# A change to a kernel

A Trainium2 kernel in raw Bass. Each change is traced through the code before it is run; then its result is given, and at the end why.

## The inputs

From the reference program:

~~~python
kernel_name = 'mk_seq_postln_d2_jaxref_r8_2f73bf'
~~~

The reference program's inputs, by name, type and shape:

~~~text
L0_attn_x: float32 [4, 1024, 128]
L0_attn_w_qkv: float32 [128, 384]
L0_attn_b_qkv: float32 [384]
L0_attn_w_proj: float32 [128, 128]
L0_attn_b_proj: float32 [128]
L0_ffn_Wr: float32 [128, 8]
L0_ffn_br: float32 [8]
L0_ffn_W1: float32 [8, 128, 512]
L0_ffn_b1: float32 [8, 512]
L0_ffn_W2: float32 [8, 512, 128]
L0_ffn_b2: float32 [8, 128]
L1_attn_Wq: float32 [128, 128]
L1_attn_bq: float32 [128]
L1_attn_Wk: float32 [128, 128]
L1_attn_bk: float32 [128]
L1_attn_Wv: float32 [128, 128]
L1_attn_bv: float32 [128]
L1_attn_Wo: float32 [128, 128]
L1_attn_bo: float32 [128]
L1_ffn_router_w: float32 [32, 128]
L1_ffn_router_bias: float32 [32]
L1_ffn_gate_w: float32 [32, 128, 128]
L1_ffn_up_w: float32 [32, 128, 128]
L1_ffn_down_w: float32 [32, 128, 128]
L1_ffn_sgate_w: float32 [512, 128]
L1_ffn_sup_w: float32 [512, 128]
L1_ffn_sdown_w: float32 [128, 512]
~~~

## The kernel

This version passes the check below. Parts that the changes do not touch are left out, as marked.

~~~python
import numpy as np
from collections import deque, namedtuple
from contextlib import ExitStack
import concourse.bass as bass
from concourse import mybir
fp32 = mybir.dt.float32
bf16 = mybir.dt.bfloat16
i32 = mybir.dt.int32
u32 = mybir.dt.uint32
ALU = mybir.AluOpType
ACT = mybir.ActivationFunctionType
AX = mybir.AxisListType
P = 128
BATCH, SEQ, C = 4, 1024, 128
N = BATCH * SEQ
TILES = N // P
TB = SEQ // P
HALF = 512
HEADS, HD = 16, 8
EPS = 1e-5
STEPS_A = 4
E0, H0, K0 = 8, 512, 2
CAP = int(np.ceil(1.2 * N / E0))
SLOTS0 = -(-CAP // P) * P
SLOT_TILES = E0 * SLOTS0 // P
E1, H1, K1 = 32, 128, 4
TILES1 = N * K1 // P + E1
REGION = N + P
ROWS1 = E1 * REGION + E1 * P
HS = H1 * K1
PLACE_AT, GATE_AT, WIDE = C, C + 1, C + 2
OUT_OF_RANGE = 1.0e6
GH = 4
# ... lines 34 to 42 left out
class Order:
    def __init__(self, engine, sem, base=0):
        self.engine, self.sem, self.base, self.count = engine, sem, base, 0
    def done(self, instruction):
        self.count += 1
        instruction.then_inc(self.sem, 1)
        self.engine.wait_ge(self.sem, self.base + self.count)
class Later:
    def __init__(self, engine, sem, count=0):
        self.engine, self.sem, self.count = engine, sem, count
    def mark(self, instruction):
        self.count += 1
        instruction.then_inc(self.sem, 1)
    def ready(self):
        self.engine.wait_ge(self.sem, self.count)
def repeat(engine, times):
    def run(body):
        body(0)
        with engine.Fori(1, times) as i:
            body(i)
    return run
# ... lines 64 to 69 stand in the diff
    def sb(self, name, shape, dt=fp32):
        return self.ctx.enter_context(self.nc.sbuf_tensor(name, shape, dt))
    def sem(self, name):
        taken = self.ctx.enter_context(self.nc.semaphore(name))
        self.sems.append(taken)
        return taken
def tiles(i, n=TB):
    return bass.ds(i * n, n)
def stage_setup(nc, G, I):
    with ExitStack() as ctx:
        M = Mem(nc, ctx)
        filled, shaped = M.sem("filled"), M.sem("shaped")
        G.spent = M.sems
        with nc.Block() as block:
            @block.gpsimd
            def _(pool):
# ... lines 86 to 92 left out
                pool.iota(G.place_of1[:], pattern=[[1, K1], [P * K1, TILES]], base=0, channel_multiplier=K1,
# ... lines 94 to 104 left out
                pool.iota(G.place_in_tile[:], pattern=[[1, K0]], base=0, channel_multiplier=K0,
# ... lines 106 to 112 left out
def emit_clear(engine, dst, value, cleared):
    rows, width = dst.shape
    each = rows // P
    return engine.dma_start(dst.rearrange("(p s) c -> p s c", s=each),
# ... lines 117 to 139 left out
def stage_linear_attention(nc, G, I):
    NORMED = 0
    KV = 2 * C
    OUT = C + HEADS
    PER_BANK = HALF // OUT
    with ExitStack() as ctx:
        M = Mem(nc, ctx)
        w_qkv, w_proj = M.sb("wqkv_sb", [P, 3 * C]), M.sb("wproj_sb", [P, C])
        bq, bkv, bproj = M.sb("bq_sb", [P, 1]), M.sb("bkv_sb", [P, KV]), M.sb("bproj_sb", [P, C])
        w_r, b_r = M.sb("wr_sb", [P, E0]), M.sb("br_sb", [P, E0])
# ... lines 150 to 168 left out
        y_done, y_taken = M.sem("y_done"), M.sem("y_taken")
# ... lines 170 to 183 left out
        with nc.Block() as block:
            @block.sync
            def _(sp):
# ... lines 187 to 194 left out
                sp.dma_start(b_r[:], I["br"].to_broadcast([P, E0])).then_inc(weights, 16)
# ... lines 196 to 198 left out
                def load_xT(i):
                    sp.wait_ge(kv_done, i * 4)
                    sp.dma_start(xT[:], I["xT"][:, bass.ds(i * SEQ, SEQ)]).then_inc(xT_here, 16)
# ... lines 202 to 214 left out
            def _(pe):
# ... lines 216 to 253 left out
                def back(i, before, more):
                    pe.wait_ge(heads_done, i * 2 + 2)
                    pe.wait_ge(qT_done, i * 2 + 2)
                    for t in range(TB):
                        at = (t % PER_BANK) * OUT
# ... lines 259 to 265 left out
                    for t in range(TB):
# ... lines 267 to 270 left out
                        if t % 4 == 3:
                            mm.then_inc(y_done, 1)
# ... lines 273 to 292 left out
            def _(act):
# ... lines 294 to 303 left out
                def back(i, before, more):
                    if more:
                        front(i + 1)
                    for c in range(2):
                        act.wait_ge(attT_psum, i * 2 + c + 1)
                        wait_past(act, y_done, i * 2)
# ... lines 310 to 329 left out
            def _(dve):
# ... lines 331 to 360 left out
                def last(i):
                    dve.wait_ge(logits_psum, i + 1)
                    dve.tensor_tensor(G.logits0[:, tiles(i), :],
                                      B[7][:, 0:TB * E0].rearrange("p (t e) -> p t e", e=E0),
                                      b_r[:, None, :].to_broadcast([P, TB, E0]), ALU.add).then_inc(logits_done, 1)
                def back(i, before, more):
# ... lines 367 to 383 left out
                    for c in range(2):
                        dve.wait_ge(y_done, i * 2 + c + 1)
# ... lines 386 to 402 left out
class Router:
    def __init__(self, M, G, experts, chosen, name):
        self.E, self.K, self.G = experts, chosen, G
        self.cols = TILES * experts
        self.prob = M.sb(name + "_prob", [P, TILES, experts])
        self.top = M.sb(name + "_top", [P, TILES, 8])
        self.top_at = M.sb(name + "_top_at", [P, TILES, 8], u32)
        self.top_at_f = M.sb(name + "_top_at_f", [P, TILES, chosen], bf16)
        self.total = M.sb(name + "_total", [P, TILES])
        self.onehot = M.sb(name + "_onehot", [P, chosen, TILES, experts], bf16)
        self.member = M.sb(name + "_member", [P, TILES, experts], bf16)
        self.mask = M.sb(name + "_mask", [P, TILES, experts], bf16)
        self.position = M.sb(name + "_position", [P, TILES, experts])
        self.by_expert = M.sb(name + "_by_expert", [P, experts, TILES])
        self.scanned = M.sb(name + "_scanned", [P, experts, TILES])
        self.goes_on = M.sb(name + "_goes_on", [P, experts, TILES])
        self.picked = M.sb(name + "_picked", [P, TILES, experts])
        self.row = M.sb(name + "_row", [P, TILES])
        self.vec, self.exp_in, self.exp_out = M.sem(name + "_vec"), M.sem(name + "_exp_in"), M.sem(name + "_exp_out")
        self.to_count, self.counted = M.sem(name + "_to_count"), M.sem(name + "_counted")
# ... lines 423 to 476 left out
def stage_route0(nc, G, I):
    BITS = 30
    with ExitStack() as ctx:
        M = Mem(nc, ctx)
# ... lines 481 to 486 left out
        count, tried, spread = M.sb("count", [P, 3]), M.sb("tried", [P, 3]), M.sb("spread", [P, E0])
# ... lines 488 to 507 left out
        with nc.Block() as block:
            @block.sync
            def _(sp):
                sp.dma_start(same_expert[:], I["c_same_expert"]).then_inc(loaded, 16)
                sp.dma_start(first_of[:], I["c_first_of"]).then_inc(loaded, 16)
                sp.dma_start(R.goes_on[:].rearrange("p e t -> p (e t)"),
                             I["c_goes_on"][:, 0:E0 * TILES].to_broadcast([P, E0 * TILES])).then_inc(loaded, 16)
# ... lines 515 to 522 left out
            def _(pe):
# ... lines 524 to 529 left out
                with pe.Fori(0, BITS // 2) as i:
                    pe.wait_ge(cnt_in, i + 1)
                    pe.matmul(B[1][:, 0:3], same_expert[:], count[:], start=True, stop=True).then_inc(cnt_out, 1)
                pe.wait_ge(found_done, 1)
                pe.matmul(B[1][:, 0:E0], G.ones[:], spread[:], start=True, stop=True).then_inc(limit_psum, 1)
# ... lines 535 to 539 left out
                for k in range(K0):
                    for half in range(HALVES):
                        pe.wait_ge(lanes_done, k * HALVES + half + 1)
                        for t in range(half * each, (half + 1) * each):
                            mm = pe.matmul(B[7][:, 0:2 * SLOT_TILES], in_lane[:, k, t, :],
                                           whose[:, k, t].rearrange("p x s -> p (x s)"),
                                           start=(k == 0 and t == 0), stop=(k == K0 - 1 and t == TILES - 1))
                mm.then_inc(owner_psum, 1)
            @block.vector
            def _(dve):
# ... lines 550 to 562 left out
                with dve.Fori(0, BITS // 2) as i:
                    inner = Order(dve, vec_loop, i * 4)
                    for j in range(3):
                        last = dve.tensor_scalar(compared[:, j], gateT[:], tried[:, j:j + 1], None, ALU.is_ge, ALU.add,
                                                 accum_out=count[:, j:j + 1])
# ... lines 568 to 576 left out
                    assert inner.count == 4
                dve.tensor_scalar(spread[:], first_of[:], found[:], None, ALU.mult).then_inc(found_done, 1)
                dve.wait_ge(limit_psum, 1)
                order.done(dve.tensor_copy(limit[:], B[1][:, 0:E0]))
# ... lines 581 to 584 left out
                order.done(dve.tensor_reduce(room[:], B[4][:, 0:R.cols].rearrange("p (t e) -> p e t", e=E0), AX.X, ALU.add))
# ... lines 586 to 590 left out
                order.done(dve.tensor_scalar(limit[:], G.iota_e[:, 0:E0], float(SLOTS0), OUT_OF_RANGE, ALU.mult, ALU.add))
# ... lines 592 to 594 left out
                for k in range(K0):
# ... lines 596 to 604 left out
                for k in range(K0):
# ... lines 606 to 615 left out
                order.done(dve.tensor_scalar(owner[:], B[7][:, 0:SLOT_TILES], float(K0 * P), float(-K0 * P), ALU.mult, ALU.add))
# ... lines 617 to 619 left out
                order.done(dve.tensor_copy(G.place0[:], empty[:]))
                order.done(dve.tensor_scalar(owner[:], owner[:], 0.0, None, ALU.max))
                order.done(dve.tensor_copy(owner_u[:], owner[:]))
                order.done(dve.tensor_scalar(G.token0[:], owner_u[:], 1, None, ALU.logical_shift_right))
def stage_experts0(nc, G, I, S):
    HC = H0 // P
    ST = SLOTS0 // P
    FIRST = min(SLOTS0, HALF)
    PARTS = ((0, FIRST), (FIRST, SLOTS0))
    RING = 3
    with ExitStack() as ctx:
        M = Mem(nc, ctx)
        two, ring = range(2), range(RING)
        w1 = [M.sb(f"w1_{u}", [P, H0]) for u in two]
        w2 = [M.sb(f"w2_{u}", [P, HC, C]) for u in two]
        b1 = [M.sb(f"b1_{u}", [P, HC]) for u in two]
        b2 = [M.sb(f"b2_{u}", [P, C]) for u in two]
        rows = [M.sb(f"rows_{v}", [P, ST, C]) for v in ring]
        xT = [M.sb(f"exT_{u}", [P, SLOTS0]) for u in two]
# ... lines 639 to 645 stand in the diff
        with nc.Block() as block:
# ... lines 647 to 673 stand in the diff
                    u = e % 2
                    if e >= 2:
                        sp.wait_ge(y_psum, e - 1)
                    sp.dma_start(w1[u][:], I["W1"][e]).then_inc(w_here[u], 16)
                    sp.dma_start(w2[u][:], I["W2"][e]).then_inc(w_here[u], 16)
                    sp.dma_start(b1[u][:], I["b1"][e]).then_inc(w_here[u], 16)
                    if e >= 2:
                        sp.wait_ge(y_done, e - 1)
                    sp.dma_start(b2[u][:], I["b2"][e:e + 1, :].to_broadcast([P, C])).then_inc(w_here[u], 16)
                    if e == 1:
                        emit_chain_weights(sp, S, I)
# ... lines 685 to 691 stand in the diff
                        c, at = divmod(s * P, HALF)
                        mm = pe.transpose(B[c][:, at:at + P], rows[e % RING][:, s, :], G.ident[:])
                    mm.then_inc(xT_psum, 1)
                turn(0)
                for e in range(E0):
                    u = e % 2
                    pe.wait_ge(xT_done, e + 1)
# ... lines 699 to 709 left out
                    if e + 1 < E0:
                        turn(e + 1)
                    if e:
                        pe.wait_ge(y_done, e)
                    for s in range(ST):
                        n, at = divmod(s * C, HALF)
                        for c in range(HC):
                            if s == 0:
                                pe.wait_ge(h_done, e * HC + c + 1)
                            mm = pe.matmul(B[6 + n][:, at:at + C], hT[:, c, s * P:(s + 1) * P], w2[u][:, c, :],
                                           start=(c == 0 and at == 0), stop=(c == HC - 1), skip_group_check=True)
                    mm.then_inc(y_psum, 1)
            @block.scalar
            def _(act):
# ... lines 724 to 729 left out
                for e in range(E0):
# ... lines 731 to 739 left out
                        last.then_inc(h_done, 1)
                    if e + 1 < E0:
                        copy(e + 1)
            @block.vector
            def _(dve):
                for e in range(E0):
                    u = e % 2
# ... lines 747 to 753 stand in the diff
                                                 b2[u][:, None, :].to_broadcast([P, k, C]), ALU.add)
                    last.then_inc(y_done, 1)
LOAD_PARTS = 4
def emit_combine_load(sp, b, got, here, expert_out, choices):
    rows, part = SEQ * choices, SEQ * choices // LOAD_PARTS
    for q in range(LOAD_PARTS):
        t = slice(q * TB // LOAD_PARTS, (q + 1) * TB // LOAD_PARTS)
        sp.dma_start(got[:, t].rearrange("p t k c -> p t (k c)"),
                     expert_out[bass.ds(b * rows + q * part, part), :]
                     .rearrange("(t p k) c -> p t (k c)", p=P, k=choices)).then_inc(here, 16)
def emit_product(engine, b, got, gate, k):
    return engine.tensor_tensor(got[:, :, k, :], got[:, :, k, :], gate[:, tiles(b), k:k + 1].to_broadcast([P, TB, C]), ALU.mult)
# ... lines 766 to 781 left out
BUFS = 3
EVEN = 1.0
PRING = 3
class Step:
    def __init__(self, n, buf, used):
        self.n, self.buf, self.used = n, buf, used
    def next(self, by=1):
# ... lines 789 to 791 left out
def emit_load_alibi(sp, G, I, s):
    sp.dma_start(G.ka[s.buf][ALIBI_AT:ALIBI_AT + 6].rearrange("r h n -> r (h n)"), I["c_alibi"][s.n]).then_inc(G.here[s.buf], 16)
def emit_load(sp, G, I, s):
    def sl(store):
        return store[bass.ds(s.n, 1)] if not isinstance(s.n, int) else store[s.n:s.n + 1]
    q = sl(G.q_steps)
    k = sl(G.k_steps)
    for j in range(3):
        sp.dma_start(G.qa[s.buf][j * HD * 3:(j + 1) * HD * 3].rearrange("r h n -> r (h n)"),
                     q.rearrange("o i (d h) n -> (o d) i (h n)", d=HD)).then_inc(G.here[s.buf], 16)
    sp.dma_start(G.ka[s.buf][0:PROD].rearrange("r h n -> r (h n)"),
                 k.rearrange("o j (d h) n -> (o j d) (h n)", d=HD)[:, None, :].to_broadcast([3 * HD, 3, GH * SEQ])
                 ).then_inc(G.here[s.buf], 16)
def schedule(first, more, more2):
# ... lines 806 to 811 left out
    for k in range(K):
# ... lines 813 to 819 left out
        slots.append(slot)
    return slots
def step_plan():
    def flags(n):
        return n == 0, n + 1 < STEPS, n + 2 < STEPS
    count = lambda n: sum(map(len, schedule(*flags(n))))
    base = [len(MAX_UNITS) + EARLY]
    for n in range(STEPS):
        base.append(base[-1] + count(n))
    return flags, base
def run_steps(engine, body):
# ... lines 831 to 836 left out
Finish = namedtuple("Finish", "turn_att proj moments scale each turn_new logits softmax exp choose count place pick scatter paced")
LATER = Finish(turn_att=(12, 13), proj=(15, 16), moments=(18, 24), scale=26, each=2, turn_new=(28, 30), logits=32,
               softmax=(34, 35), exp=36, choose=(38, 45), count=45, place=(47, 49), pick=(50, 60), scatter=52, paced=4)
AT_ONCE = Finish(turn_att=(4, 5), proj=(7, 8), moments=(10, 12), scale=14, each=4, turn_new=(15, 16), logits=18,
                 softmax=(20, 20), exp=21, choose=(22, 27), count=27, place=(29, 30), pick=(31, 42), scatter=32, paced=2)
FINISH = {0: LATER, 1: LATER, 2: AT_ONCE}
QKV_UNITS = [("turn_x", 0), ("turn_x", 1), ("q", 0), ("k", 0), ("q", 1), ("k", 1), ("v", 0), ("v", 1)]
FINISH_UNITS = [("turn_att", 0), ("turn_att", 1), ("proj", 0), ("proj", 1), ("turn_new", 0), ("turn_new", 1),
                ("logits", 0), ("count", 0)]
QKV_AT, SCALE_AT, PARTS_AT, REST_AT = 4, 1, (11, 12, 14, 15), (12, 13, 15, 16)
BIAS_AT, COMBINE_AT, MOMENTS_AT, NORM_AT = 3, 21, (25, 30), 31
def side_units():
    at = {}
    for b in range(BATCH):
        if b + 1 < BATCH:
            for n, (kind, c) in enumerate(QKV_UNITS):
                at[b * BATCH_SLOTS + QKV_AT + n] = kind, b + 1, c
        if b:
            f, base = FINISH[b - 1], b * BATCH_SLOTS
            for kind, slots in (("turn_att", f.turn_att), ("proj", f.proj), ("turn_new", f.turn_new),
                                ("logits", (f.logits,)), ("count", (f.count,))):
                for c, r in enumerate(slots):
                    assert base + r not in at
# ... lines 860 to 874 left out
class Chain:
    def __init__(self, M, G):
        self.G, self.bank = G, G.bank[7]
        self.w_q, self.w_k, self.w_v, self.w_o = [M.sb(f"w{x}_sb", [P, C]) for x in "qkvo"]
        self.b_q, self.b_k = M.sb("bq1_sb", [P, 1]), M.sb("bk1_sb", [P, 1])
        self.b_v, self.b_o = M.sb("bv1_sb", [P, C]), M.sb("bo_sb", [P, C])
        self.w_r, self.b_r = M.sb("wr1_sb", [P, E1]), M.sb("br1_sb", [P, E1])
        self.xT = M.sb("side_xT", [P, SEQ])
        self.x_alt = M.sb("x_alt", [P, TB, WIDE])
        self.stats, self.mv = M.sb("side_stats", [P, TB, 6]), M.sb("side_mv", [P, TB, 2])
        self.var_eps, self.less_mean, self.rstd, self.shift = [
            [M.sb(f"{name}_{x}", [P, TB]) for x in "qr"] for name in ("var_eps", "less_mean", "rstd", "shift")]
        self.att = [M.sb(f"att{u}", [P, TB, HEADS // GH, GH * HD]) for u in range(2)]
        self.attT = M.sb("attT_sb", [P, SEQ])
        self.logits, self.prob = M.sb("logits1", [P, TB, E1]), M.sb("prob1", [P, TB, E1])
        self.total = M.sb("total1", [P, TB])
        self.top, self.top_at = M.sb("top1", [P, TB, 8]), M.sb("top_at1", [P, TB, 8], u32)
        self.top_at_f = M.sb("top_at_f1", [P, TB, K1], bf16)
        self.onehot = M.sb("onehot1", [P, K1, TB, E1], bf16)
        self.member, self.mask = M.sb("member1", [P, TB, E1], bf16), M.sb("mask1", [P, TB, E1], bf16)
        self.by_expert, self.scanned = M.sb("by_expert1", [P, E1, TB]), M.sb("scanned1", [P, E1, TB])
        self.goes_on = M.sb("goes_on1", [P, E1, TB])
        self.position, self.picked = M.sb("position1", [P, TB, E1]), M.sb("picked1", [P, TB, E1])
        self.start0, self.start, self.row = M.sb("start0", [P, E1]), M.sb("start1", [P, E1]), M.sb("row1", [P, TB])
        self.weights = M.sem("side_weights")
        self.side, self.side_read = M.sem("side"), M.sem("side_read")
        self.steps, self.start_set = M.sem("side_steps"), M.sem("start_set")
        self.var_done, self.norm_done, self.scaled = [
            [M.sem(f"{name}_{x}") for x in "qr"] for name in ("var_done", "norm_done", "scaled")]
        self.rstd_done = [M.sem(f"rstd_done_{x}") for x in "qr"]
        self.biased = M.sem("biased")
        self.exp_in, self.exp_out, self.to_count = M.sem("exp_in1"), M.sem("exp_out1"), M.sem("to_count1")
        self.rows_ready, self.placed = M.sem("rows_ready"), M.sem("placed1")
        self.scattered = [M.sem(f"scattered{u}") for u in range(2)]
        self.alt_here, self.xT_kept = M.sem("alt_here"), M.sem("xT_kept")
# ... lines 910 to 914 left out
    def read_past(self, engine, unit):
        engine.wait_ge(self.side_read, SIDE_NO[unit] + 1)
    def written(self, engine, unit):
        engine.wait_ge(self.side, SIDE_NO[unit] + 1)
# ... lines 919 to 928 left out
    G, bank = S.G, S.bank_of(unit)
# ... lines 930 to 939 left out
    elif kind in ("q", "k"):
# ... lines 941 to 1006 left out
def emit_rest(engine, S, Q, s, b):
    engine.wait_ge(Q.part_done[s], b * 3 + 1)
    engine.tensor_tensor(Q.full[s][:], Q.full[s][:], Q.parts[s][:, 0, :], ALU.subtract).then_inc(Q.rest_done[s], 1)
def emit_last_part(engine, S, Q, s, b):
    engine.wait_ge(Q.part_done[s], b * 3 + 2)
    engine.tensor_tensor(Q.parts[s][:, 2, :], Q.full[s][:], Q.parts[s][:, 1, :], ALU.subtract).then_inc(Q.part_done[s], 1)
# ... lines 1013 to 1026 left out
    G, got = S.G, Q.got
# ... lines 1028 to 1030 left out
    before = 1 + (b - 1) * 4
# ... lines 1032 to 1037 left out
def emit_places1(pool, S, b, k):
    G, u = S.G, k % 2
    source = scatter_source(S, b, k)
    before = b * (K1 // 2) + k // 2
# ... lines 1042 to 1047 left out
    pool.wait_ge(S.rows_ready, b * K1 + k + 1)
    pool.tensor_copy(source[:, :, PLACE_AT], G.place_of1[:, k, tiles(b)]).then_inc(S.placed, 1)
    pool.tensor_copy(source[:, :, GATE_AT], G.gate1[:, tiles(b), k]).then_inc(S.placed, 1)
    pool.wait_ge(S.placed, 2 * (b * K1 + k + 1))
def emit_scatter1(pool, S, b, k, t):
    G = S.G
    pool.indirect_dma_start(
        out=G.sorted1, out_offset=bass.IndirectOffsetOnAxis(ap=G.to_row1[:, b * TB + t, k:k + 1], axis=0),
        in_=scatter_source(S, b, k)[:, t, :], in_offset=None, bounds_check=ROWS1 - 1,
        oob_is_err=False).then_inc(S.scattered[k % 2], 16)
# ... lines 1058 to 1077 left out
def emit_side_vector(dve, S, Q, unit):
# ... lines 1079 to 1081 left out
    if kind == "v":
        rows = Q.v_rows[b % 2]
# ... lines 1084 to 1167 left out
def pick(dve, S, order, b):
    G = S.G
# ... lines 1170 to 1182 left out
    for k in range(K1):
# ... lines 1184 to 1191 left out
        dve.wait_ge(S.rows_ready, b * K1 + k + 1)
class Queue:
    def __init__(self):
        self.waiting = deque()
    def add(self, work):
        self.waiting.append(work)
# ... lines 1198 to 1207 left out
class Qkv:
    def __init__(self, M):
        self.got = M.sb("got", [P, TB, K0, C])
        self.full = [M.sb("q_full", [P, SEQ]), M.sb("k_full", [P, SEQ])]
        self.parts = [M.sb("q_parts", [P, 3, SEQ], bf16), M.sb("k_parts", [P, 3, SEQ], bf16)]
        self.v_rows = [M.sb(f"v_rows{u}", [P, HEADS // GH, TB, GH, HD + 1]) for u in range(2)]
        self.b_q_scaled = M.sb("b_q_scaled", [P, 1])
        self.got_here, self.summed = M.sem("got_here"), M.sem("summed")
        self.part_done, self.rest_done = [M.sem("q_part"), M.sem("k_part")], [M.sem("q_rest"), M.sem("k_rest")]
        self.parts_kept, self.widened, self.ones_set = M.sem("parts_kept"), M.sem("v_widened"), M.sem("v_ones")
        self.bias_scaled = M.sem("b_q_scaled_done")
    def y(self, t):
        return self.got[:, t, 0, :]
def stage_attention(nc, G, I, S):
    with ExitStack() as ctx:
        M = Mem(nc, ctx)
# ... lines 1224 to 1226 left out
        here = G.here = [M.sem(f"operands_here{b}") for b in range(BUFS)]
# ... lines 1228 to 1242 left out
        SMALL, OUT = (4, 5), 6
# ... lines 1244 to 1249 left out
        with nc.Block() as block:
            @block.sync
            def _(sp):
# ... lines 1253 to 1261 left out
                def keep_alt(b):
                    sp.wait_ge(S.scaled[1], (b + 1) * TB)
                    if b:
                        sp.wait_ge(S.scattered[1], b * (K1 // 2) * TB * 16)
# ... lines 1266 to 1365 left out
            def _(pe):
# ... lines 1367 to 1372 left out
                def emit_small(number, odd, s, what):
# ... lines 1374 to 1385 left out
                    else:
                        b = (s.buf + ahead) % BUFS
                        qt, seg, h0, heads, width = u
                        if u == MAX_UNITS[0]:
                            t = s.next(ahead) if ahead else s
                            pe.wait_ge(here[b], t.used * LOADS + LOADS)
# ... lines 1392 to 1628 left out
def stage_tail(nc, G, I, S):
# ... lines 1630 to 1632 left out
    with ExitStack() as ctx:
        M = Mem(nc, ctx)
# ... lines 1635 to 1648 left out
        with nc.Block() as block:
            @block.sync
            def _(sp):
# ... lines 1652 to 1658 left out
                sp.wait_ge(S.scattered[1], LAST * (K1 // 2) * TB * 16)
                sp.dma_start(S.x_alt[:, :, 0:C], S.x(LAST)).then_inc(S.alt_here, 16)
                sp.wait_ge(ends_done, 1)
                for e in range(0, E1, 8):
                    _, rows = nc.values_load_multi_w_load_instructions(
                        end_row[0:1, e:e + 8], engines=(mybir.EngineType.SP,), min_val=0, max_val=E1 * REGION - P,
                        skip_runtime_bounds_check_because="a region holds one row for each token and a tile more")
                    for row in rows:
                        sp.dma_start(G.sorted1[bass.ds(row, P), :], G.blank[:]).then_inc(ends_cleared, 16)
# ... lines 1668 to 1670 left out
            def _(pool):
                emit_norm(pool, S, 1, LAST)
                at = 0
                for b, first in ((LAST - 1, FINISH[LAST - 1].paced), (LAST, 0)):
                    for k in range(first, K1):
                        emit_places1(pool, S, b, k)
                        for t in range(TB):
                            pool.wait_ge(gu_psum, at // 2 + (1 if b < LAST else -2))
                            emit_scatter1(pool, S, b, k, t)
                            at += 2 if b < LAST else 1
                for u in range(2):
                    pool.wait_ge(S.scattered[u], BATCH * (K1 // 2) * TB * 16)
                pool.wait_ge(G.cleared, 32)
            @block.tensor
            def _(pe):
# ... lines 1686 to 1705 left out
                for kind, what in order:
                    if kind == "half":
                        half(what)
                    elif kind == "finish":
                        emit_side_tensor(pe, S, None, (what[0], LAST, what[1]))
# ... lines 1711 to 1717 left out
            def _(act):
                for kind, what in order:
                    if kind == "half":
                        for c in range(HC):
                            act.wait_ge(gu_psum, what * HC + c + 1)
                            if c < 2:
                                wait_past(act, h_done, what * HC)
                            else:
                                act.wait_ge(h_done, what * HC + c - 1)
                            act.activation(silu[c % 2][:], B[2 * (c % 2)], ACT.Silu).then_inc(silu_done, 1)
                    elif kind == "finish" and what[0] in ("turn_att", "turn_new"):
                        if what == ("turn_new", 0):
                            emit_scale(act, S, 1, LAST, x_last, 0, TB)
                        emit_side_scalar(act, S, None, (what[0], LAST, what[1]))
                    elif kind == "finish" and what[0] == "logits":
                        emit_exp1(act, S, LAST)
            @block.vector
            def _(dve):
# ... lines 1736 to 1769 left out
                for kind, what in order:
                    if kind == "half":
                        half(what, 8 if what < 3 else 1)
                    elif kind == "table":
# ... lines 1774 to 1780 left out
                    elif what == ("proj", 1):
# ... lines 1782 to 1785 left out
                    elif what == ("logits", 0):
# ... lines 1787 to 1790 left out
                    elif what == ("count", 0):
# ... lines 1792 to 1795 left out
def stage_experts1(nc, G, I):
    FT, RING = 4, 4
    GROUPS = TILES1 // FT
    with ExitStack() as ctx:
        M = Mem(nc, ctx)
        two = range(2)
        w_gu, w_d = G.w_gu, G.w_down
        rows = [M.sb(f"g_rows{v}", [P, FT, WIDE]) for v in range(RING)]
        place, place_done = M.sb("g_place", [P, TILES1], u32), M.sem("place_done")
        gate, gate_done = M.sb("g_gate", [P, TILES1]), M.sem("gate_done")
# ... lines 1806 to 1812 stand in the diff
        GU = lambda u: G.psum[:, 2 + 2 * u:4 + 2 * u, :].rearrange("p b (s x h) -> p (b s) x h", s=2, x=2)
        def rolled(engine, body, head, tail):
            assert (GROUPS - head - tail) % RING == 0
            for n in range(head):
                body(n, n % RING)
            with engine.Fori(0, (GROUPS - head - tail) // RING) as i:
                for r in range(RING):
                    body(i * RING + head + r, (head + r) % RING)
            for n in range(GROUPS - tail, GROUPS):
                body(n, n % RING)
        def uses(n, v, each):
            return n // RING * each if isinstance(n, int) else (n - v) * (each // RING)
        with nc.Block() as block:
            @block.sync
            def _(sp):
                for sem in G.spent:
                    sp.sem_clear(sem)
                def load(n, v):
                    if not isinstance(n, int) or n >= RING:
                        sp.wait_ge(xT_psum, n - RING + 1)
                        sp.wait_ge(place_done, n - RING + 1)
                        sp.wait_ge(gate_done, n - RING + 1)
                    _, at = nc.values_load_multi_w_load_instructions(
                        G.tile_row[0:1, bass.ds(n * FT, FT)], engines=(mybir.EngineType.SP,),
                        min_val=0, max_val=ROWS1 // P - 1, skip_runtime_bounds_check_because=
                        "stage_tail adds whole regions to tile numbers below TILES1")
                    for t in range(FT):
                        sp.dma_start(rows[v][:, t, :], G.sorted1[bass.ds(at[t] * P, P), :]).then_inc(here[v], 16)
                rolled(sp, load, RING, 0)
            @block.tensor
            def _(pe):
                def load_experts(first, groups):
                    _, values = nc.values_load_multi_w_load_instructions(
                        G.tile_expert[0:1, bass.ds(first * FT, groups * FT)], engines=(mybir.EngineType.PE,),
# ... lines 1847 to 1849 left out
                def emit_xT(n, v):
                    u = v % 2
                    pe.wait_ge(here[v], uses(n, v, FT * 16) + FT * 16)
                    if not isinstance(n, int) or n >= 2:
                        pe.wait_ge(xT_done, n - 1)
                    for s in range(FT):
                        mm = pe.transpose(B[u][:, s * P:(s + 1) * P], rows[v][:, s, 0:C], G.ident[:])
                    mm.then_inc(xT_psum, 1)
                def emit_gu(n, u, es):
# ... lines 1859 to 1861 left out
                    for s in range(FT):
                        at = (s % 2) * 2 * H1
                        mm = pe.matmul(B[2 + 2 * u + s // 2][:, at:at + 2 * H1], xT[u][:, s * P:(s + 1) * P],
                                       w_gu[:, bass.ds(es[s] * (2 * H1), 2 * H1)], start=(s % 2 == 0), stop=True,
                                       skip_group_check=True)
                    mm.then_inc(gu_psum, 1)
                def emit_hT(n, u):
# ... lines 1869 to 1871 left out
                    for s in range(FT):
                        mm = pe.transpose(B[6][:, s * P:(s + 1) * P], h[u][:, s, :], G.ident[:])
                    mm.then_inc(hT_psum, 1)
                def emit_y(n, u, es):
                    pe.wait_ge(hT_done, n + 1)
                    if not isinstance(n, int) or n >= 1:
                        pe.wait_ge(y_done, n)
                    for s in range(FT):
                        mm = pe.matmul(B[7][:, s * C:(s + 1) * C], hT[u][:, s * P:(s + 1) * P],
                                       w_d[:, bass.ds(es[s] * C, C)], start=(s == 0), stop=True, skip_group_check=True)
                    mm.then_inc(y_psum, 1)
                def two_groups(n, v):
                    emit_xT(n + 1, v + 1)
                    es = load_experts(n - 2, 4)
                    emit_gu(n, 0, es[2 * FT:3 * FT])
                    emit_y(n - 2, 0, es[:FT])
                    emit_hT(n - 1, 1)
                    if not isinstance(n, int) or n + 2 < GROUPS:
                        emit_xT(n + 2, (v + 2) % RING)
                    emit_gu(n + 1, 1, es[3 * FT:])
                    emit_y(n - 1, 1, es[FT:2 * FT])
# ... lines 1893 to 1897 left out
                emit_gu(0, 0, es[:FT])
                emit_xT(2, 2)
                emit_gu(1, 1, es[FT:])
# ... lines 1901 to 1903 left out
                with pe.Fori(0, (GROUPS - 8) // RING) as i:
                    two_groups(i * RING + 6, 2)
                    two_groups(i * RING + 8, 0)
                es = two_groups(GROUPS - 2, 2)
                emit_y(GROUPS - 2, 0, es[2 * FT:3 * FT])
                emit_hT(GROUPS - 1, 1)
                emit_y(GROUPS - 1, 1, es[3 * FT:])
            @block.scalar
            def _(act):
# ... lines 1913 to 1917 left out
                def body(n, v):
                    u = v % 2
                    if not isinstance(n, int) or n + 1 < GROUPS:
# ... lines 1921 to 1927 left out
            @block.vector
            def _(dve):
                def emit_hT(n, u):
                    dve.wait_ge(hT_psum, n + 1)
                    if not isinstance(n, int) or n >= 2:
                        dve.wait_ge(y_psum, n - 1)
                    dve.tensor_copy(hT[u][:], B[6]).then_inc(hT_done, 1)
# ... lines 1935 to 1941 stand in the diff
                def take_place(n, v):
                    dve.wait_ge(here[v], uses(n, v, FT * 16) + FT * 16)
                    dve.tensor_copy(place[:, bass.ds(n * FT, FT)], rows[v][:, :, PLACE_AT]).then_inc(place_done, 1)
                    dve.tensor_copy(gate[:, bass.ds(n * FT, FT)], rows[v][:, :, GATE_AT]).then_inc(gate_done, 1)
                def body(n, v):
                    u = v % 2
                    if not isinstance(n, int) or n + 1 < GROUPS:
                        take_place(n + 1, (v + 1) % RING)
                    if not isinstance(n, int) or n >= 2:
                        emit_y(n - 2, (v + 2) % RING)
# ... lines 1952 to 1954 left out
                    dve.tensor_tensor(h[u][:], GU(u)[:, :, 1, :], silu[u][:], ALU.mult).then_inc(h_done, 1)
                    if not isinstance(n, int) or n >= 1:
                        emit_hT(n - 1, 1 - u)
                take_place(0, 0)
                rolled(dve, body, 6, 2)
                emit_y(GROUPS - 2, (GROUPS - 2) % RING)
                emit_hT(GROUPS - 1, 1)
# ... lines 1962 to 1976 stand in the diff
    with ExitStack() as ctx:
        M = Mem(nc, ctx)
        got = [M.sb(f"f_got{b}", [P, TB, K1, C]) for b in range(BATCH)]
        pair, x_new = M.sb("f_pair", [P, HALF_TILES, C]), [M.sb(f"f_new{u}", [P, HALF_TILES, C]) for u in range(2)]
        stats, mv = M.sb("f_stats", [P, HALF_TILES, 6]), M.sb("f_mv", [P, HALF_TILES, 2])
        var_eps, less_mean = M.sb("f_var_eps", [P, HALVES, HALF_TILES]), M.sb("f_less_mean", [P, HALVES, HALF_TILES])
        rstd, shift = M.sb("f_rstd", [P, HALVES, HALF_TILES]), M.sb("f_shift", [P, HALVES, HALF_TILES])
# ... lines 1984 to 1989 left out
        with nc.Block() as block:
# ... lines 1991 to 1998 left out
            def _(dve):
                order = Order(dve, measured)
                for i in range(HALVES):
                    y, t = acc(i), rows_of(i)
                    dve.wait_ge(got_here[i], 2 * 16)
                    part = [got[i // 2][:, t, k, :] for k in range(K1)]
# ... lines 2005 to 2031 left out
            def _(sp):
                rows = HALF * K1 // 2
                for i in range(HALVES):
                    for q in range(2):
                        t = slice(rows_of(i).start + q * 2, rows_of(i).start + q * 2 + 2)
                        sp.dma_start(got[i // 2][:, t].rearrange("p t k c -> p t (k c)"),
                                     G.expert_out1[(2 * i + q) * rows:(2 * i + q + 1) * rows, :]
                                     .rearrange("(t p k) c -> p t (k c)", p=P, k=K1)).then_inc(got_here[i], 16)
# ... lines 2040 to 2046 left out
class Shared:
    pass
def build(nc, I, out):
    G = Shared()
    with ExitStack() as ctx:
        M = Mem(nc, ctx)
        G.psum = ctx.enter_context(nc.psum_tensor("psum", [P, 8, HALF], fp32))
        G.bank = [G.psum[:, b, :] for b in range(8)]
        G.x_wide = M.sb("x_rows", [P, TILES, WIDE])
        G.x_rows = G.x_wide[:, :, 0:C]
        G.blank = M.sb("blank", [P, WIDE])
        G.ident, G.ones = M.sb("ident", [P, P]), M.sb("ones_sb", [P, P])
        G.ones_b, G.before_b = M.sb("ones_b", [P, P], bf16), M.sb("before_b", [P, P], bf16)
        G.place_of1 = M.sb("place_of1", [P, K1, TILES])
        G.lane_b, G.tile_after_b = M.sb("lane_b", [P, P], bf16), M.sb("tile_after_b", [P, TILES], bf16)
        G.place_in_tile = M.sb("place_in_tile", [P, K0])
        G.var_ready, G.rstd_ready = M.sem("var_ready"), M.sem("rstd_ready")
        G.steps, G.product_done = M.sem("steps"), M.sem("product_done")
        G.cleared = M.sem("cleared")
        G.minus_half = M.sb("minus_half", [P, TILES])
        G.q_steps = nc.dram_tensor("q_steps", [STEPS, 3, GH * HD, SEQ], bf16, kind="Internal").ap()
        G.k_steps = nc.dram_tensor("k_steps", [STEPS, 3, GH * HD, SEQ], bf16, kind="Internal").ap()
        G.xT_dram = nc.dram_tensor("xT_dram", [P, N], fp32, kind="Internal").ap()
        G.x_dram = nc.dram_tensor("x_dram", [N, C], fp32, kind="Internal").ap()
        G.sorted1 = nc.dram_tensor("sorted1", [ROWS1, WIDE], fp32, kind="Internal").ap()
        G.expert_out1 = nc.dram_tensor("expert_out1", [K1 * N, C], fp32, kind="Internal").ap()
        G.expert_out0 = nc.dram_tensor("expert_out0", [K0 * N, C], fp32, kind="Internal").ap()
        G.iota_e, G.iota_p = M.sb("iota_e", [P, E1]), M.sb("iota_p", [P, 2])
        G.iota_eb = M.sb("iota_eb", [P, E1], bf16)
        G.logits0 = M.sb("logits0", [P, TILES, E0])
        stage_setup(nc, G, I)
        stage_linear_attention(nc, G, I)
        G.gate0 = M.sb("gate0", [P, TILES, K0])
        G.token0, G.place0 = M.sb("token0", [P, SLOT_TILES], u32), M.sb("place0", [P, SLOT_TILES], u32)
# ... lines 2081 to 2083 left out
        G.gate1, G.to_row1 = M.sb("gate1", [P, TILES, K1]), M.sb("to_row1", [P, TILES, K1], u32)
        G.tile_expert, G.tile_row = M.sb("tile_expert", [1, 2 * P], i32), M.sb("tile_row", [1, 2 * P], i32)
        stage_attention(nc, G, I, S)
        G.acc = M.sb("acc", [P, TILES, C])
        G.w_gu, G.w_down = M.sb("w_gu", [P, E1 * 2 * H1]), M.sb("w_down", [P, E1 * C])
# ... lines 2089 to 2091 left out
def alibi_rows():
# ... lines 2093 to 2099 left out
    rows = np.stack(parts, 1).reshape(HEADS // GH, GH, 3, SEQ).transpose(0, 2, 1, 3).reshape(HEADS // GH, 3, GH * SEQ)
    rows = np.concatenate([rows, np.ones_like(rows)], 1)
# ... lines 2102 to 2134 left out
    I = {k[3:]: nc.dram_tensor(k, a.shape, mybir.dt.from_np(a.dtype), kind="ExternalInput").ap()
         for k, a in arrays.items()}
# ... lines 2137 to 2140 left out
~~~

## The check

Each version is built for the chip and then run in the instruction-level simulator with its race detector on. The run must end, and the outputs must be finite and agree with the reference within bounds. A version can fail by a data race, a semaphore race, a deadlock, NaN or inf, wrong values, a read of memory that it has not written, or a refusal by the build. The simulator fills memory that was never written with NaN and refuses most reads of bytes that still belong to an earlier tile.

## Change 1, to the kernel above

~~~diff
--- before.py
+++ after.py
@@ -64,6 +64,19 @@
 def wait_past(engine, sem, count):
     if not isinstance(count, int) or count > 0:
         engine.wait_ge(sem, count)
+class Spaced:
+    def __init__(self, pool, landed):
+        self.pool, self.landed, self.count = pool, landed, 0
+    def start(self, **transfer):
+        sem = self.landed[self.count % 2]
+        if self.count >= 2:
+            self.pool.wait_ge(sem, self.count // 2 * 16)
+        self.pool.indirect_dma_start(oob_is_err=False, **transfer).then_inc(sem, 16)
+        self.count += 1
+def wait_landed(engine, landed, count):
+    for u in range(2):
+        if count > u:
+            engine.wait_ge(landed[u], (count + 1 - u) // 2 * 16)
 class Mem:
     def __init__(self, nc, ctx):
         self.nc, self.ctx, self.sems = nc, ctx, []
@@ -639,7 +652,11 @@
         hT = M.sb("hT", [P, HC, SLOTS0])
         y = [M.sb(f"ey_{u}", [P, ST, C]) for u in two]
         w_here = [M.sem(f"w_here{u}") for u in two]
-        rows_here, y_kept = [M.sem(f"rows_here{v}") for v in ring], [M.sem(f"y_kept{u}") for u in two]
+        landed = [M.sem(f"landed{u}") for u in two]
+        moves = [("gather", e) for e in range(RING)]
+        for e in range(E0):
+            moves += [("scatter", e)] + ([("gather", e + RING)] if e + RING < E0 else [])
+        landed_by = lambda what, e: (moves.index((what, e)) + 1) * ST
         xT_psum, xT_done, h_psum, h_done = M.sem("xT_psum"), M.sem("xT_done"), M.sem("h_psum"), M.sem("h_done")
         y_psum, y_done = M.sem("y_psum"), M.sem("y_done")
         B = G.bank
@@ -647,27 +664,21 @@
             @block.gpsimd
             def _(pool):
                 pool.wait_ge(G.cleared, 32)
-                def gather(e):
-                    if e >= RING:
+                spaced = Spaced(pool, landed)
+                for what, e in moves:
+                    if what == "scatter":
+                        pool.wait_ge(y_done, e + 1)
+                    elif e >= RING:
                         pool.wait_ge(xT_psum, e - RING + 1)
                     for s in range(ST):
-                        pool.indirect_dma_start(
-                            out=rows[e % RING][:, s, :], out_offset=None, in_=G.x_dram,
-                            in_offset=bass.IndirectOffsetOnAxis(ap=G.token0[:, e * ST + s:e * ST + s + 1], axis=0),
-                            bounds_check=N - 1, oob_is_err=False).then_inc(rows_here[e % RING], 16)
-                for e in range(RING):
-                    gather(e)
-                for e in range(E0):
-                    pool.wait_ge(y_done, e + 1)
-                    for s in range(ST):
-                        pool.indirect_dma_start(
-                            out=G.expert_out0, out_offset=bass.IndirectOffsetOnAxis(ap=G.place0[:, e * ST + s:e * ST + s + 1], axis=0),
-                            in_=y[e % 2][:, s, :], in_offset=None, bounds_check=K0 * N - 1,
-                            oob_is_err=False).then_inc(y_kept[e % 2], 16)
-                    if e + RING < E0:
-                        gather(e + RING)
-                for u in two:
-                    pool.wait_ge(y_kept[u], E0 // 2 * ST * 16)
+                        at = e * ST + s
+                        if what == "scatter":
+                            spaced.start(out=G.expert_out0, out_offset=bass.IndirectOffsetOnAxis(ap=G.place0[:, at:at + 1], axis=0),
+                                         in_=y[e % 2][:, s, :], in_offset=None, bounds_check=K0 * N - 1)
+                        else:
+                            spaced.start(out=rows[e % RING][:, s, :], out_offset=None, in_=G.x_dram,
+                                         in_offset=bass.IndirectOffsetOnAxis(ap=G.token0[:, at:at + 1], axis=0), bounds_check=N - 1)
+                wait_landed(pool, landed, spaced.count)
             @block.sync
             def _(sp):
                 for e in range(E0):
@@ -685,7 +696,7 @@
             @block.tensor
             def _(pe):
                 def turn(e):
-                    pe.wait_ge(rows_here[e % RING], (e // RING + 1) * ST * 16)
+                    wait_landed(pe, landed, landed_by("gather", e))
                     if e:
                         pe.wait_ge(xT_done, e)
                     for s in range(ST):
@@ -747,7 +758,7 @@
                     dve.wait_ge(y_psum, e + 1)
                     dve.wait_ge(w_here[u], (e // 2 + 1) * 64)
                     if e >= 2:
-                        dve.wait_ge(y_kept[u], e // 2 * ST * 16)
+                        wait_landed(dve, landed, landed_by("scatter", e - 2))
                     for n, (a, b) in enumerate(PARTS):
                         k = (b - a) // P
                         last = dve.tensor_tensor(y[u][:, a // P:b // P, :], B[6 + n][:, 0:b - a].rearrange("p (s c) -> p s c", c=C),
@@ -1806,7 +1817,7 @@
         xT = [M.sb(f"g_xT{u}", [P, FT * P]) for u in two]
         silu, h = [M.sb(f"g_silu{u}", [P, FT, H1]) for u in two], [M.sb(f"g_h{u}", [P, FT, H1]) for u in two]
         hT, y = [M.sb(f"g_hT{u}", [P, FT * P]) for u in two], [M.sb(f"g_y{v}", [P, FT, C]) for v in range(RING)]
-        here, kept = [M.sem(f"rows_here{v}") for v in range(RING)], [M.sem(f"y_kept{v}") for v in range(RING)]
+        here, kept = [M.sem(f"rows_here{v}") for v in range(RING)], [M.sem(f"y_kept{u}") for u in two]
         xT_psum, xT_done, gu_psum, silu_done, h_done = M.sem("xT_psum"), M.sem("xT_done"), M.sem("gu_psum"), M.sem("silu_done"), M.sem("h_done")
         hT_psum, hT_done, y_psum, y_done = M.sem("hT_psum"), M.sem("hT_done"), M.sem("y_psum"), M.sem("y_done")
         B = G.bank
@@ -1935,7 +1946,8 @@
                 def emit_y(n, v):
                     dve.wait_ge(y_psum, n + 1)
                     if not isinstance(n, int) or n >= RING:
-                        dve.wait_ge(kept[v], uses(n, v, 16 * FT))
+                        for u in two:
+                            dve.wait_ge(kept[u], (n - RING + 1) * (16 * FT // 2))
                     dve.wait_ge(gate_done, n + 1)
                     dve.tensor_tensor(y[v][:], B[7].rearrange("p (s c) -> p s c", c=C),
                                       gate[:, bass.ds(n * FT, FT), None].to_broadcast([P, FT, C]), ALU.mult).then_inc(y_done, 1)
@@ -1962,15 +1974,14 @@
                 emit_y(GROUPS - 1, (GROUPS - 1) % RING)
             @block.gpsimd
             def _(pool):
+                spaced = Spaced(pool, kept)
                 for n in range(GROUPS):
                     pool.wait_ge(y_done, n + 1)
                     for t in range(FT):
-                        pool.indirect_dma_start(
+                        spaced.start(
                             out=G.expert_out1, out_offset=bass.IndirectOffsetOnAxis(ap=place[:, n * FT + t:n * FT + t + 1], axis=0),
-                            in_=y[n % RING][:, t, :], in_offset=None, bounds_check=K1 * N - 1,
-                            oob_is_err=False).then_inc(kept[n % RING], 16)
-                for v in range(RING):
-                    pool.wait_ge(kept[v], GROUPS // RING * FT * 16)
+                            in_=y[n % RING][:, t, :], in_offset=None, bounds_check=K1 * N - 1)
+                wait_landed(pool, kept, spaced.count)
 def stage_combine1(nc, G, I, out):
     HALF_TILES = TB // 2
     HALVES = 2 * BATCH
~~~

### Trace

1. Hunks in order.
- `Spaced`: starts indirect transfers on two alternating semaphores. `wait_landed`: waits both up to a transfer count.
- experts0 declarations: `rows_here` (3) and `y_kept` (2) replaced by `landed` (2), with `moves` and `landed_by`.
- experts0 pool: one loop over `moves`, gathers to `rows`, scatters from `y`, final wait.
- `turn` on PE: waits through `wait_landed`.
- DVE in experts0: `y[u]` reuse wait changed.
- experts1: `kept` shrinks from 4 to 2; `emit_y` wait changed; pool loop uses `Spaced`; final wait changed.

2. `Spaced.start`. Transfer c uses `landed[c % 2]`. For c=0 and 1 there is no wait. For c=2 it waits sem0 >= 16, which is transfer 0 alone. For c=3, sem1 >= 16. For c=4, sem0 >= 32. For c=79, sem1 >= 39*16=624; the odd transfers below 79 number 39. So at most one transfer per semaphore is in flight. The Trainium skill's page "DMA: Bandwidth & Descriptors" warns that two in-flight DMAs sharing one semaphore can fill a partial count early; here the second is not issued until the first has given its full 16. Each threshold k*16 can therefore be met by the first k transfers only.

3. `wait_landed`. For count 5: sem0 >= (6//2)*16=48 (transfers 0, 2, 4), sem1 >= (5//2)*16=32 (1, 3). For count 20: 160 and 160. For count 25: 208 and 192, that is 13 even and 12 odd transfers. For count 1 only u=0 is waited. The rounding is exact in both parities.

4. `moves`. CAP = 615, SLOTS0 = 640, ST = 5. Order: g0 g1 g2 s0 g3 s1 g4 s2 g5 s3 g6 s4 g7 s5 s6 s7, positions 0 to 15, 80 transfers. The removed code made three gathers, then scatter e followed by gather e+3: the same sequence. `at = e * ST + s` gives the same token0 and place0 columns, at most 39 of 40. The waits kept are `y_done` e+1 before a scatter and `xT_psum` e-2 before a gather with e >= 3.

5. Do PE readers see complete rows? `turn(0)` waits count 5: all of g0. `turn(3)` waits (4+1)*5=25, positions 0 through 4, so s0 and g3 are in. `turn(7)` waits 13*5=65: sem0 >= 528, sem1 >= 512. The last gather, g7, occupies transfers 60 to 64, with 33 even and 32 odd transfers below 65. The rows are complete in each case.
The opposite direction, g3 overwriting `rows[0]`, needs `xT_psum` >= 1, signalled by the last transpose of turn(0), and matmul-class instructions complete in order. Covered.

6. Can the stricter waiting form a cycle? `turn(3)` runs in PE trip e=2, before that trip's y matmuls, and now needs s0 landed. s0 needs `y_done` 1, which needs `y_psum` 1 from trip 0. `turn(4)`, trip 3, needs s1, thus `y_done` 2 and trip 1. `turn(7)`, trip 6, needs s4 and `y_done` 5; DVE at e=4 needs s2 landed, which is position 7, count 40, including g4 at position 6. g4 needs `xT_psum` 2, signalled in trip 0. DVE at e=7 needs s5, position 13, count 70, including g7, which needs `xT_psum` 5 from trip 3. Every arrow points to an earlier trip, and waits inside `start` refer only to transfers already issued. No cycle.

7. `y[u]` reuse. DVE e=2 writes `y[0]` after count 20, all of s0. e=3 waits landed_by("scatter", 1) = 30, all of s1. e=7 waits 70, all of s5. The first two experts need no wait. The final `wait_landed(pool, landed, 80)` asks 640 on both, so `expert_out0` is whole before the block ends. Every removed `y_kept` and `rows_here` use that is printed has its replacement; omitted lines 699 to 709 and 724 to 739 cannot be checked for the old names.

8. Calls and operands. `start` adds `oob_is_err=False` and passes out, offsets, in_ and `bounds_check` by keyword, the same set as before, once each. Gathers give `out_offset=None`, scatters `in_offset=None`. No duplicate keyword arises. `spaced.count` is read at the end of static Python loops, so it is a plain integer.

9. experts1. TILES1 = 160, FT = 4, GROUPS = 40: 160 transfers, four per group, two on each semaphore. DVE writes `y[v]` for group n after group n-4 has landed, or (n-3)*4 transfers, (n-3)*2 each, times 16 = (n-3)*32. The code's `(n - RING + 1) * (16 * FT // 2)` is (n-3)*32. For n=4: 32 on both, transfers 0 to 3, group 0. For n=39: 1152 = 72*16, transfers through 143, group 35. Exact.

10. In the rolled part, n reaches `emit_y` as `i*4 + 6 + r - 2`, at least 4, so the non-integer branch never asks less than 32. The wait operand is an affine expression, like the former `(n - v) * (...)`. In the integer head, n-2 is 0 to 3 and takes no wait. The new local `u` in `emit_y` does not touch `body`'s `u`, which belongs to another function.

11. Pool in experts1 waits `y_done` n+1, then spaced waits on older transfers. DVE's group n waits only group n-4, whose issue needs `y_done` n-3. No cycle. The place column is written before the gate column; `emit_y` waits `gate_done` n+1 ahead of the multiply that raises `y_done`, as before the diff. The final count 160 asks 1280 per semaphore; printed code already waits 1024 on `S.scattered`.

12. Semaphore supply. Five fewer are taken across the two stages. `G.spent` refers to setup's `M.sems`, which the diff does not alter. How ids are recycled is not printed; a smaller demand gives no visible new alias.

13. Weighing. No fault was found. The riskiest access is DVE's overwrite of `y[v]` in experts1 while scatters may still read it; `dve.wait_ge(kept[u], (n - RING + 1) * (16 * FT // 2))` on both semaphores closes it, with the spacing in `start` making each threshold exact. The residual risk is semaphore recycling or an omitted use of an old name. The forecast is that the version should pass.

Verdict before the run: it passes the check (chance of passing: 93 in 100).

### Result

The version passed the check.

## Why change 1 passed

A near version failed with a semaphore race:

~~~text
SemaphoreRace: Pool (I-1205) waits for semaphore $177 rows_here0 >= 16, which can be met by Pool (I-1199) (incremented it to 16) and also by Pool (I-1202) (incremented it to 32): on hardware the wait may pass after either.
~~~

From that version to this one:

~~~diff
--- before.py
+++ after.py
@@ -66,12 +66,16 @@
         engine.wait_ge(sem, count)
 class Spaced:
-    LAG = 2
-    def __init__(self, pool):
-        self.pool, self.landing = pool, deque(maxlen=self.LAG)
-    def start(self, sem, count, **transfer):
-        if len(self.landing) == self.LAG:
-            self.pool.wait_ge(*self.landing[0])
+    def __init__(self, pool, landed):
+        self.pool, self.landed, self.count = pool, landed, 0
+    def start(self, **transfer):
+        sem = self.landed[self.count % 2]
+        if self.count >= 2:
+            self.pool.wait_ge(sem, self.count // 2 * 16)
         self.pool.indirect_dma_start(oob_is_err=False, **transfer).then_inc(sem, 16)
-        self.landing.append((sem, count))
+        self.count += 1
+def wait_landed(engine, landed, count):
+    for u in range(2):
+        if count > u:
+            engine.wait_ge(landed[u], (count + 1 - u) // 2 * 16)
 class Mem:
     def __init__(self, nc, ctx):
@@ -649,5 +653,9 @@
         y = [M.sb(f"ey_{u}", [P, ST, C]) for u in two]
         w_here = [M.sem(f"w_here{u}") for u in two]
-        rows_here, y_kept = [M.sem(f"rows_here{v}") for v in ring], [M.sem(f"y_kept{u}") for u in two]
+        landed = [M.sem(f"landed{u}") for u in two]
+        moves = [("gather", e) for e in range(RING)]
+        for e in range(E0):
+            moves += [("scatter", e)] + ([("gather", e + RING)] if e + RING < E0 else [])
+        landed_by = lambda what, e: (moves.index((what, e)) + 1) * ST
         xT_psum, xT_done, h_psum, h_done = M.sem("xT_psum"), M.sem("xT_done"), M.sem("h_psum"), M.sem("h_done")
         y_psum, y_done = M.sem("y_psum"), M.sem("y_done")
@@ -657,27 +665,19 @@
             def _(pool):
                 pool.wait_ge(G.cleared, 32)
-                spaced = Spaced(pool)
-                def gather(e):
-                    if e >= RING:
+                spaced = Spaced(pool, landed)
+                for what, e in moves:
+                    if what == "scatter":
+                        pool.wait_ge(y_done, e + 1)
+                    elif e >= RING:
                         pool.wait_ge(xT_psum, e - RING + 1)
                     for s in range(ST):
-                        spaced.start(
-                            rows_here[e % RING], (e // RING * ST + s + 1) * 16,
-                            out=rows[e % RING][:, s, :], out_offset=None, in_=G.x_dram,
-                            in_offset=bass.IndirectOffsetOnAxis(ap=G.token0[:, e * ST + s:e * ST + s + 1], axis=0),
-                            bounds_check=N - 1)
-                for e in range(RING):
-                    gather(e)
-                for e in range(E0):
-                    pool.wait_ge(y_done, e + 1)
-                    for s in range(ST):
-                        spaced.start(
-                            y_kept[e % 2], (e // 2 * ST + s + 1) * 16,
-                            out=G.expert_out0, out_offset=bass.IndirectOffsetOnAxis(ap=G.place0[:, e * ST + s:e * ST + s + 1], axis=0),
-                            in_=y[e % 2][:, s, :], in_offset=None, bounds_check=K0 * N - 1)
-                    if e + RING < E0:
-                        gather(e + RING)
-                for u in two:
-                    pool.wait_ge(y_kept[u], E0 // 2 * ST * 16)
+                        at = e * ST + s
+                        if what == "scatter":
+                            spaced.start(out=G.expert_out0, out_offset=bass.IndirectOffsetOnAxis(ap=G.place0[:, at:at + 1], axis=0),
+                                         in_=y[e % 2][:, s, :], in_offset=None, bounds_check=K0 * N - 1)
+                        else:
+                            spaced.start(out=rows[e % RING][:, s, :], out_offset=None, in_=G.x_dram,
+                                         in_offset=bass.IndirectOffsetOnAxis(ap=G.token0[:, at:at + 1], axis=0), bounds_check=N - 1)
+                wait_landed(pool, landed, spaced.count)
             @block.sync
             def _(sp):
@@ -697,5 +697,5 @@
             def _(pe):
                 def turn(e):
-                    pe.wait_ge(rows_here[e % RING], (e // RING + 1) * ST * 16)
+                    wait_landed(pe, landed, landed_by("gather", e))
                     if e:
                         pe.wait_ge(xT_done, e)
@@ -759,5 +759,5 @@
                     dve.wait_ge(w_here[u], (e // 2 + 1) * 64)
                     if e >= 2:
-                        dve.wait_ge(y_kept[u], e // 2 * ST * 16)
+                        wait_landed(dve, landed, landed_by("scatter", e - 2))
                     for n, (a, b) in enumerate(PARTS):
                         k = (b - a) // P
@@ -1818,5 +1818,5 @@
         silu, h = [M.sb(f"g_silu{u}", [P, FT, H1]) for u in two], [M.sb(f"g_h{u}", [P, FT, H1]) for u in two]
         hT, y = [M.sb(f"g_hT{u}", [P, FT * P]) for u in two], [M.sb(f"g_y{v}", [P, FT, C]) for v in range(RING)]
-        here, kept = [M.sem(f"rows_here{v}") for v in range(RING)], [M.sem(f"y_kept{v}") for v in range(RING)]
+        here, kept = [M.sem(f"rows_here{v}") for v in range(RING)], [M.sem(f"y_kept{u}") for u in two]
         xT_psum, xT_done, gu_psum, silu_done, h_done = M.sem("xT_psum"), M.sem("xT_done"), M.sem("gu_psum"), M.sem("silu_done"), M.sem("h_done")
         hT_psum, hT_done, y_psum, y_done = M.sem("hT_psum"), M.sem("hT_done"), M.sem("y_psum"), M.sem("y_done")
@@ -1947,5 +1947,6 @@
                     dve.wait_ge(y_psum, n + 1)
                     if not isinstance(n, int) or n >= RING:
-                        dve.wait_ge(kept[v], uses(n, v, 16 * FT))
+                        for u in two:
+                            dve.wait_ge(kept[u], (n - RING + 1) * (16 * FT // 2))
                     dve.wait_ge(gate_done, n + 1)
                     dve.tensor_tensor(y[v][:], B[7].rearrange("p (s c) -> p s c", c=C),
@@ -1974,14 +1975,12 @@
             @block.gpsimd
             def _(pool):
-                spaced = Spaced(pool)
+                spaced = Spaced(pool, kept)
                 for n in range(GROUPS):
                     pool.wait_ge(y_done, n + 1)
                     for t in range(FT):
                         spaced.start(
-                            kept[n % RING], (n // RING * FT + t + 1) * 16,
                             out=G.expert_out1, out_offset=bass.IndirectOffsetOnAxis(ap=place[:, n * FT + t:n * FT + t + 1], axis=0),
                             in_=y[n % RING][:, t, :], in_offset=None, bounds_check=K1 * N - 1)
-                for v in range(RING):
-                    pool.wait_ge(kept[v], GROUPS // RING * FT * 16)
+                wait_landed(pool, kept, spaced.count)
 def stage_combine1(nc, G, I, out):
     HALF_TILES = TB // 2
~~~

The rule, stated by the message and by the Trainium skill's DMA page: a wait below the full total is sound only if no other increment in flight can meet it. The break was likeliest at the throttle wait before a new transfer.

In the near version, `self.pool.wait_ge(*self.landing[0])` waited on the semaphore chosen by `rows_here[e % RING]`. The first two transfers, both of expert 0's gather, incremented `rows_here0`, and both could be in flight when the wait before the third asked for `>= 16`. The message names that wait (I-1205) and the two increments, I-1199 and I-1202. On the chip sixteen engine increments drawn from both transfers could fill the 16.

Now `sem = self.landed[self.count % 2]` puts neighbouring transfers on different semaphores. `self.pool.wait_ge(sem, self.count // 2 * 16)` runs before each reuse, so transfer 2 waits for transfer 0 alone, and one semaphore never has two transfers in flight. Readers follow the global order: `landed_by` gives 25 for the gather of expert 3, so PE waits 208 and 192. In the second expert stage `(n - RING + 1) * (16 * FT // 2)` gives 32 at group 4, the first four scatters, and 1152 at group 39, those through transfer 143.

The trace in hindsight. The forecast was right. Step 2 decided it: at most one transfer in flight per semaphore, so each threshold is met by one set of increments. Steps 3, 5, 7 and 9 carried that to the readers, and step 6 ruled out a cycle. Steps 7 and 12 left doubts on unprinted lines, namely old semaphore names and the recycling of semaphores; step 10 took it without a printed rule that the builder accepts the rolled wait operand. The pass settles these for the build and simulator; no run on a chip is shown.

To carry over. When a change adds a wait that limits transfers in flight, list every transfer that may still increment that semaphore at the wait. If a partial count can be filled by two of them, alternate semaphores by global issue number and recompute every reader's count from that order.
